# A change to a kernel

A Trainium2 kernel in raw Bass for eight cores. Each change is traced through the code before it is run; then its result is given, and at the end why.

## The inputs

From the reference program:

~~~python
kernel_name = 'mk_early_fusion_d1_tok_img768_r4_040168'
~~~

The reference program's inputs, by name, type and shape, before any split over the cores:

~~~text
x: float32 [32, 3, 128, 128]
txt: float32 [32, 77, 192]
L0_tok_conv_w: float32 [192, 3, 16, 16]
L0_tok_conv_b: float32 [192]
L0_tok_pos_table: float32 [1024, 192]
L0_attn_w_norm1: float32 [192]
L0_attn_W_in: float32 [384, 192]
L0_attn_W_gate: float32 [384, 192]
L0_attn_W_xproj: float32 [128, 384]
L0_attn_W_dt: float32 [384, 96]
L0_attn_b_dt: float32 [384]
L0_attn_A_log: float32 [384, 16]
L0_attn_D_skip: float32 [384]
L0_attn_W_out: float32 [192, 384]
L0_attn_w_ffn_norm: float32 [192]
L0_attn_W_up: float32 [512, 192]
L0_attn_W_gate_ffn: float32 [512, 192]
L0_attn_W_down: float32 [192, 512]
L0_ffn_ln1_g: float32 [192]
L0_ffn_ln1_b: float32 [192]
L0_ffn_in_w: float32 [576, 192]
L0_ffn_in_b: float32 [576]
L0_ffn_out_w: float32 [192, 192]
L0_ffn_out_b: float32 [192]
L0_ffn_mlp_w1: float32 [192, 768]
L0_ffn_mlp_b1: float32 [768]
L0_ffn_mlp_w2: float32 [768, 192]
L0_ffn_mlp_b2: float32 [192]
L0_ffn_ln2_g: float32 [192]
L0_ffn_ln2_b: float32 [192]
L0_ffn_gate_w: float32 [4, 192]
L0_ffn_gate_b: float32 [4]
L0_ffn_exp_w1: float32 [4, 192, 768]
L0_ffn_exp_b1: float32 [4, 768]
L0_ffn_exp_w2: float32 [4, 768, 192]
L0_ffn_exp_b2: float32 [4, 192]
~~~

## The kernel

This version passes the check below. Parts that the changes do not touch are left out, as marked.

~~~python
import concourse.bass as bass
import numpy as np
from concourse import mybir
from contextlib import ExitStack
ALU = mybir.AluOpType
ACT = mybir.ActivationFunctionType
AX = mybir.AxisListType
F32 = mybir.dt.float32
F32R = mybir.dt.float32r
NCORES = 8
BATCH, C_IN, IMG, PATCH = 32, 3, 128, 16
B = BATCH // NCORES
SIDE = IMG // PATCH
NP, NTXT = SIDE * SIDE, 77
L = NP + NTXT
E = 192
E1 = E - 128
KC = C_IN * PATCH * PATCH // 128
GB = 2
G = B // GB
N = GB * L
TILES = [(t, min(128, N - t)) for t in range(0, N, 128)]
NT = len(TILES)
DI, S, R = 384, 16, 96
MD = DI // 128
HF = 512
MF = HF // 128
H, HD = 12, E // 12
HP = 64
MH = H * HP // 128
MQ = 2 * E // 128
LE = L + 1
HID, NEXP = 768, 4
MM = HID // 128
EW = 2 * HID + MM * E
LH = [(0, 71), (71, 70)]
VW = 2 * HD
# ... lines 38 to 45 stand in the diff
LN_EPS, RMS_EPS = 1e-5, 1e-6
ROOTS = [2, 1, 2, 1]
VEC = {}
for _name, _w in (("w1n", 2), ("wfn", 2), ("g1", 2), ("b1", 2), ("g2", 2), ("b2", 2), ("bdt", MD),
                  ("alog", MD * S), ("dsk", MD), ("mb1", MM), ("eb1", NEXP * MM), ("kone", 1)):
    VEC[_name] = (sum(w for _, w in VEC.values()), _w)
VW_ALL = sum(w for _, w in VEC.values())
# ... lines 53 to 59 stand in the diff
PE_, ACT_, DVE_, POOL_ = "pe", "act", "dve", "pool"
def in_order(text):
# ... lines 62 to 64 left out
        group, kind = name.split(".")
# ... lines 66 to 73 left out
class Rings:
    def __init__(self):
        self.at, self.tenant, self.sums = [0, 0], [None] * 8, {}
    def next(self, unit):
        kind, g, k = unit
# ... lines 79 to 82 left out
        at = self.at[ring] + self.at[ring] % n
        bank = (0 if ring else 4) + at % 4
        return bank, [u for u in dict.fromkeys(self.tenant[bank:bank + n]) if u]
    def take(self, unit):
        kind, g, k = unit
        bank, before = self.next(unit)
# ... lines 89 to 98 left out
        return bank, before
def place_banks():
    rings = Rings()
# ... lines 102 to 109 stand in the diff
        "B.S*2 A.m1 B.S A.m2 B.S*2 A.m2 B.S*2 A.m2 B.mt B.pl B.S2*2 A.tr B.S2*2 A.gate B.mt A.e1*3 A.cbt A.e1*2 "
        "A.b2*3 A.e1 B.ctx A.e1*2 B.sum A.e1*4 B.pl A.eo B.S2*2 A.eo*2 B.S2*2 A.e1*4 B.ctx A.e1*2 B.sum A.eo*2 "
# ... lines 112 to 127 stand in the diff
        "B.norm A.ow*3 B.scale B.x3 B.qp*3 B.S*4 A.m2 B.S*2 A.m2 B.S*2 A.m2 A.norm B.pl A.scale A.xs A.gate A.top "
        "A.cbt A.b2*3 B.sum B.pl A.w1 A.eo*3 A.w1 B.sum A.eo*2 B.ow*3 A.eo B.m2*3 B.norm A.eo B.scale A.eo*2 B.xs "
# ... lines 130 to 136 stand in the diff
        self.sem, self.per = sem, per
    def at(self, g, k=None):
        return g * self.per + (self.per if k is None else k)
class Chain:
    def __init__(self, signal, eng):
        self.rises, self.eng, self.k = signal, eng, 0
    def link(self, ins):
# ... lines 144 to 158 stand in the diff
        def sb(name, *shape, dtype=F32):
            return ctx.enter_context(nc.sbuf_tensor(name, list(shape), dtype))
        def sbs(name, *shape):
            return [sb(f"{name}_{g}", *shape) for g in range(G)]
        def signal(name, per):
            return Signal(ctx.enter_context(nc.semaphore(name)), per)
        def norms(name, per):
            return [signal(f"{name}_{k}", per) for k in range(5)]
        W = {n: sb("w_" + n, 128, *WEIGHTS[n]) for n in WEIGHTS}
        ew_at = nc.sbuf_base
        ew = sb("ew", 128, 2, EW)
        vec = sb("vec", 128, VW_ALL)
        ident = sb("ident", 128, 128)
        mb2 = sb("mb2", 128, E)
        eb2 = sb("eb2", NEXP, E)
        earlier = sb("earlier", 128, NEXP, NEXP)
        negA = sb("negA", 128, MD * S)
        half = sb("half", 128, 2, NT)
        place = sb("place", 2 * H, MH, 128, dtype=F32R)
        split = sb("split", 128, 4, 128, dtype=F32R)
        pick = sb("pick", 128, 128)
        h0n, h0, xa, hn = (sbs(n, 128, NT, E) for n in ("h0n", "h0", "xa", "hn"))
        acc2 = h0n
# ... lines 182 to 184 left out
        scans_at = nc.sbuf_base
        zu, dt, acc = (sbs(n, 128, MD, N) for n in ("zu", "dt", "acc"))
# ... lines 187 to 191 left out
        cl = gf[:, 0:MD, :]
# ... lines 193 to 202 left out
        cxT = sb("cxT", 128, MC, N)
# ... lines 204 to 213 left out
        def aligned(place):
            return -(-place // 32) * 32
        def at(place, name, *shape, dtype=F32R):
            return nc.alloc_sbuf_tensor_at(name, list(shape), dtype, offset=place)
# ... lines 218 to 232 stand in the diff
        early = pT[:, :, :].rearrange("p a l -> p (a l)")
        cw = cut(early, 0, KC, E)
        halves = [slice(0, KC // 2), slice(KC // 2, KC)]
# ... lines 236 to 247 stand in the diff
        s_load = {n: signal(f"weights_in_{n}", 0) for n in LOADS}
        s_memset, s_negA, s_posb = signal("memsets_done", 0), signal("negA_ready", 0), signal("positions_ready", 0)
        s_set = {n: signal(f"scaled_{n}", 0) for n in ("front", "ffn", "attn")}
        s_conv, e_conv = signal("conv_done", 1), signal("conv_evac", 1)
# ... lines 252 to 258 stand in the diff
        s_whi, s_wlo = signal("first_layer_upper", NEXP), signal("first_layer_lower", NEXP)
        s_w2hi, s_w2lo = signal("second_layer_upper", NEXP), signal("second_layer_lower", NEXP)
        s_glo = signal("expert1_lower", NEXP * MM)
        s_mv = [signal(f"moments_{k}", n) for k, n in enumerate(ROOTS)]
# ... lines 263 to 274 stand in the diff
        s_gu, s_tg, e_gu = signal("gate_up_done", MF), signal("ffn_tanh", MF), signal("gate_up_evac", MF)
        s_wd, e_wd = signal("down_done", NT), signal("down_evac", NT)
# ... lines 277 to 284 left out
        s_sum, s_ctx = signal("row_sums_spread", GB), signal("ctx_divided", GB)
# ... lines 286 to 292 left out
        s_e1, e_e1 = signal("expert1_done", NEXP * MM), signal("expert1_evac", NEXP * MM)
        s_e2, e_e2 = signal("expert2_done", NEXP * NT), signal("expert2_evac", NEXP * NT)
# ... lines 295 to 301 stand in the diff
        def hold(eng, name):
            eng.sem_inc(s_past[name].sem, 1)
        def tok(view):
# ... lines 305 to 307 left out
        def padded(slot):
            return slot.rearrange("p (m b l) -> p m b l", m=MD, b=GB)[:, :, :, 1:LP]
        def bx_in_psum():
            return P[:, BXB:BXB + 2, :].rearrange("p k n -> p (k n)")[:, 0:NPAD]
# ... lines 312 to 317 stand in the diff
        def loads_of(g, x):
            return x + 1 + 2 * g if g == 0 or x >= 2 else NEXP
# ... lines 320 to 323 left out
        def _(sp):
            def load(names, sem):
                for n in names:
                    dst = {"vec": vec[:], "ident": ident[:], "place": place0[0:2 * H], "split": split0, "pick": pick[:],
                           "mb2": mb2[:], "eb2": eb2[:], "earlier": earlier[:]}
                    sp.dma_start(dst[n] if n in dst else W[n][:], dram[n]).then_inc(sem.sem, 16)
            def expert_weights(x, slot):
                first_layer(x, slot)
                second_layer(x, slot)
            def first_layer(x, slot):
                sp.dma_start(ew[:, slot, 0:2 * HID], dram["ew"][x, :, 0:2 * HID]).then_inc(s_ew[slot].sem, 16)
            def second_layer(x, slot):
                sp.dma_start(ew[:, slot, 2 * HID:EW], dram["ew"][x, :, 2 * HID:EW]).then_inc(s_ew2[slot].sem, 16)
            for s_half, slabs in zip(s_first, halves):
                sp.dma_start(cw[:, slabs, :], dram["cw"][:, slabs, :]).then_inc(s_half.sem, 16)
                sp.dma_start(xp[0][:, slabs, :], dram["patches"][0][:, slabs, :]).then_inc(s_half.sem, 16)
# ... lines 340 to 362 stand in the diff
                sp.wait_ge(s_rows.sem, s_rows.at(g))
                for j in range(S * g, S * g + S):
                    if j >= NBC:
# ... lines 366 to 371 stand in the diff
                    first_layer((slot + 2 + 2 * g) % NEXP, slot)
                for slot in range(2):
                    sp.wait_ge(s_e2.sem, s_e2.at(g, NT * (slot + 1)))
                    second_layer((slot + 2 + 2 * g) % NEXP, slot)
# ... lines 376 to 382 stand in the diff
            mm = nc.tensor.matmul
            def bank_of(item):
                bank, before = PLACES[item]
                for kind, g, k in before:
                    if kind == "y":
# ... lines 388 to 399 stand in the diff
            def tile_out(g, t, bank, lhs, rhs, done, slabs):
                t0, rows = TILES[t]
                for j, (kt, krows) in enumerate(slabs):
                    last = mm(P[0:rows, bank, 0:E], lhs[0:krows, kt, t0:t0 + rows], rhs[0:krows, kt, :],
                              start=(j == 0), stop=(j == len(slabs) - 1))
                last.then_inc(done.sem, 1)
# ... lines 406 to 410 left out
            for item in ORDER[PE_]:
                kind, g, k = item
                bank = bank_of(item)
                if kind == "conv":
                    if g:
                        pe.wait_ge(s_xp.sem, 16)
                    for kt in range(KC):
                        if g == 0 and kt % (KC // 2) == 0:
                            pe.wait_ge(s_first[kt // (KC // 2)].sem, 32)
                        last = mm(P[:, bank, 0:E], xp[g][:, kt, :], cw[:, kt, :], start=(kt == 0), stop=(kt == KC - 1))
                    last.then_inc(s_conv.sem, 1)
# ... lines 422 to 450 stand in the diff
                    last.then_inc(s_xpj.sem, 1)
                elif kind == "dt":
                    if k == 0:
                        pe.wait_ge(e_xpj.sem, e_xpj.at(g))
                    mm(P[:, bank, 0:N], W["wdt"][:, 0, 128 * k:128 * k + 128], xd[g][:, :], start=True, stop=True
                       ).then_inc(s_dtp.sem, 1)
                elif kind == "sum_s":
# ... lines 458 to 465 stand in the diff
                    if k == 0:
                        pe.wait_ge(e_y.sem, e_y.at(g))
                        pe.wait_ge(s_load["ffn"].sem, 16 * len(LOADS["ffn"]))
                    tile_out(g, k, bank, acc[g], W["wout"], s_wo, [(j, 128) for j in range(MD)])
                elif kind == "gu":
                    if k == 0:
                        pe.wait_ge(e_tr[1].sem, e_tr[1].at(g))
                        pe.wait_ge(s_set["ffn"].sem, 1)
                    k2(bank, W["wgf"], k, hT[g])
                    k2(bank + 1, W["wup"], k, hT[g]).then_inc(s_gu.sem, 1)
                elif kind == "dn":
                    if k == 0:
                        pe.wait_ge(e_gu.sem, e_gu.at(g))
# ... lines 479 to 482 left out
                        pe.wait_ge(s_set["attn"].sem, 3)
                        pe.wait_ge(s_load["attn"].sem, 16 * len(LOADS["attn"]))
                    k2(bank, W["wqk"], k, hT[g]).then_inc(s_qp.sem, 1)
# ... lines 486 to 559 left out
                        pe.wait_ge(s_load["mlp"].sem, 16 * len(LOADS["mlp"]))
# ... lines 561 to 599 left out
                elif kind == "eo":
# ... lines 601 to 611 left out
                    t0, rows = TILES[t]
                    for m in range(MM):
# ... lines 614 to 617 left out
                        last = mm(P[0:rows, bank, 0:E], lo, w_hi, start=False, stop=(m == MM - 1))
                    last.then_inc(s_e2.sem, 1)
        @block.scalar
        def _(act):
# ... lines 622 to 628 stand in the diff
                kind, g, k = item
                bank = PLACES[item][0] if item in PLACES else None
                if kind == "tr":
# ... lines 632 to 637 stand in the diff
                        if scale:
                            kw["scale"] = V(scale, slab, rows)
                        if bias:
# ... lines 641 to 643 left out
                    if k == 4:
                        act.wait_ge(s_hc.sem, G * S)
                        for slab, r, to in ((0, slice(0, 128), x_hi), (1, slice(0, E1), x_lo), (1, slice(E1, 128), x_hi)):
                            A(to[g][r, slab, :], P[r, bank + slab, 0:N], ACT.Identity,
                              scale=vec[r, VEC["g2"][0] + slab:VEC["g2"][0] + slab + 1],
                              bias=vec[r, VEC["b2"][0] + slab:VEC["b2"][0] + slab + 1]).then_inc(e_x.sem, 1)
                        r = slice(E1, 128)
                        A(x_all[g][r, :], P[r, bank + 1, 0:N], ACT.Identity,
                          scale=vec[r, VEC["g2"][0] + 1:VEC["g2"][0] + 2],
                          bias=vec[r, VEC["b2"][0] + 1:VEC["b2"][0] + 2]).then_inc(e_x.sem, 1)
                elif kind == "w2":
# ... lines 655 to 658 left out
                    A(second_hi[slot][:, :, :], expert(k)[1], ACT.Copy).then_inc(s_w2hi.sem, 1)
                elif kind == "w1":
                    j, slot = NEXP * g + k, k % 2
                    act.wait_ge(s_ew[slot].sem, 16 * (j // 2 + 1))
                    if j == 0:
                        act.wait_ge(s_h.sem, G * S)
                        act.wait_ge(s_add.sem, s_add.at(G - 1))
# ... lines 666 to 699 stand in the diff
                elif kind == "qp":
                    act.wait_ge(s_qp.sem, s_qp.at(g, k + 1))
                    A(qk_hi[:, k, :], P[:, bank, 0:N], ACT.Identity).then_inc(s_hi.sem, 1)
                elif kind == "qk":
# ... lines 704 to 706 left out
                    A(dst[:, m, :, 0:L], tok(P[:, bank, 0:N]), ACT.Identity, **kw).then_inc(e_qk.sem, 1)
                elif kind == "v":
                    n = LH[k % 2][1]
                    act.wait_ge(s_v.sem, s_v.at(g, k + 1))
                    A(vaug[0:n, k, :].rearrange("p (h w) -> p h w", w=VW)[:, :, 0:HD],
                      P[0:n, bank, 0:E].rearrange("p (h w) -> p h w", w=HD), ACT.Copy).then_inc(e_v.sem, 1)
                elif kind == "mt":
                    act.wait_ge(s_mt.sem, s_mt.at(g, k + 1))
                    A(mT[:, 0:L], P[0:2 * H, bank, 0:L], ACT.Copy).then_inc(e_mt.sem, 1)
                elif kind == "S2":
# ... lines 717 to 720 left out
                    src = P[0:n, bank:bank + 2, 0:3 * LE].rearrange("p a (c l) -> p a c l", l=LE)
# ... lines 722 to 744 left out
        def _(dve):
# ... lines 746 to 828 left out
            T.tensor_tensor(posb, posb, convb, ALU.add).then_inc(s_posb.sem, 1)
            for item in ORDER[DVE_]:
                kind, g, k = item
                bank = PLACES[item][0] if item in PLACES else None
# ... lines 833 to 851 stand in the diff
                elif kind == "scale" and k == 1:
# ... lines 853 to 855 left out
                elif kind == "norm" and k == 2:
                    dve.wait_ge(e_wd.sem, e_wd.at(g))
# ... lines 858 to 899 left out
                elif kind == "z":
                    dve.wait_ge(s_tanh.sem, s_tanh.at(g, k + 1))
# ... lines 902 to 914 stand in the diff
                        dve.wait_ge(s_u.sem, s_u.at(g))
                    dve.wait_ge(s_bc[j % NBC].sem, 16 * (j // NBC + 1))
                    if j:
                        dve.wait_ge(s_h.sem, j)
                    T.tensor_tensor(padded(bx_in_psum()),
                                    toks(zu[g][:, :, :]), b_or_c(j, 0), ALU.mult).then_inc(s_bx.sem, 1)
                elif kind == "rec":
                    j = S * g + k
                    dve.wait_ge(s_bx.sem, j + 1)
                    dve.wait_ge(s_ab.sem, MD * (j + 1))
                    if j >= NRING:
                        dve.wait_ge(s_add.sem, j - NRING + 1)
# ... lines 927 to 937 stand in the diff
                        ins = scaled(xa[g], h0n[g], g, 0, 2, t)
                    ins.then_inc(s_x1.sem, 1)
                elif kind == "x3":
                    dve.wait_ge(s_sc[2].sem, s_sc[2].at(g))
                    for t in range(NT):
                        ins = scaled(xa[g], h0[g], g, 2, 2, t)
                    ins.then_inc(s_x3.sem, 1)
# ... lines 945 to 948 left out
                elif kind == "gu":
# ... lines 950 to 953 left out
                    T.tensor_tensor(v, v, P[:, bank + 1, 0:N], ALU.mult).then_inc(e_gu.sem, 1)
# ... lines 955 to 962 left out
                elif kind == "S":
# ... lines 964 to 968 left out
                    src = P[0:n, bank:bank + 2, 0:3 * LE].rearrange("p a (c l) -> p a c l", l=LE)[:, :, :, 0:L]
                    T.tensor_reduce(dst, src, AX.X, ALU.max, negate=True).then_inc(e_S.sem, 1)
# ... lines 971 to 975 left out
                elif kind == "pl":
                    dve.wait_ge(s_nm.sem, s_nm.at(g, k + 1))
                    v = qr[:, :, k, 0:L].rearrange("p (h m) l -> p h m l", h=2)
                    T.tensor_tensor(v, v.bitcast(F32),
                                    P[:, bank:bank + 2, 0:3 * LE].rearrange("p h (m l) -> p h m l", l=LE)[:, :, :, 0:L],
# ... lines 981 to 989 stand in the diff
                    plus_psum(g, k, bank, xa[g], s_ow, e_ow)
# ... lines 991 to 1018 left out
        def _(pool):
            Q = nc.gpsimd
            def inverse_roots(g, k):
                sm, n = sms[k > 0][g], ROOTS[k]
                pool.wait_ge(s_mv[k].sem, s_mv[k].at(g))
                Q.tensor_tensor(sm[:, 2:2 + n, :], sm[:, 0:n, :], half[:, 0:n, :], ALU.pow).then_inc(s_sc[k].sem, 1)
            pool.wait_ge(s_memset.sem, MEMSETS)
            for kind, g, k in ORDER[POOL_]:
                if kind == "norm":
# ... lines 1028 to 1032 left out
                    elif k == 3:
                        for t, (t0, rows) in enumerate(TILES):
                            Q.tensor_tensor(acc2[g][0:rows, t, :], h0[g][0:rows, t, :], hn[g][0:rows, t, :], ALU.add
                                            ).then_inc(s_h1x.sem, 1)
# ... lines 1037 to 1055 stand in the diff
                    for t, (t0, rows) in enumerate(TILES):
                        pool.wait_ge(e_ow.sem, e_ow.at(g, t + 1))
                        Q.tensor_tensor(hn[g][0:rows, t, :], xa[g][0:rows, t, :], mb2[0:rows, :], ALU.add
                                        ).then_inc(s_x5b.sem, 1)
def layouts(np, i):
# ... lines 1061 to 1066 left out
    def cols(v, k):
# ... lines 1068 to 1072 left out
    A, F = "L0_attn_", "L0_ffn_"
# ... lines 1074 to 1078 left out
    wqk = bias_row(inw[:2 * E].T, inb[:2 * E])
    split = np.zeros((4, 32, 2, HP), np.float32)
    for kind, parts in enumerate(((0, 1), (2,), (0, 2), (1,))):
# ... lines 1082 to 1089 left out
    place = np.zeros((2, H, MH, 128), np.float32)
# ... lines 1091 to 1103 left out
         "win": tiles(w[A + "W_in"].T), "wgate": tiles(w[A + "W_gate"].T), "wxp": tiles(w[A + "W_xproj"].T),
         "wdt": tiles(w[A + "W_dt"].T), "wout": tiles(w[A + "W_out"].T), "wgf": tiles(w[A + "W_gate_ffn"].T),
         "wup": tiles(w[A + "W_up"].T), "wdn": tiles(w[A + "W_down"].T),
         "wqk": tiles(wqk), "split": np.tile(split.reshape(4, 32, 128).transpose(1, 0, 2), (4, 1, 1)),
# ... lines 1108 to 1117 left out
         "ident": np.eye(128), "earlier": np.tile(np.tril(np.ones((NEXP, NEXP)), -1), (128, 1, 1))}
# ... lines 1119 to 1124 left out
    arrays, dram = [{} for _ in range(NCORES)], {}
    for name, a in layouts(np, inputs).items():
        split = name in ("patches", "txt")
# ... lines 1128 to 1131 left out
        dram[name] = nc.dram_tensor("in_" + name, shape, F32, kind="ExternalInput").ap()
# ... lines 1133 to 1136 left out
~~~

## The check

Each version is built for the chip and then run in the instruction-level simulator with its race detector on. The run must end, and the outputs must be finite and agree with the reference within bounds. A version can fail by a data race, a semaphore race, a deadlock, NaN or inf, wrong values, a read of memory that it has not written, or a refusal by the build. The simulator fills memory that was never written with NaN and refuses most reads of bytes that still belong to an earlier tile.

## Change 1, to the kernel above

~~~diff
--- before.py
+++ after.py
@@ -38,8 +38,9 @@
 MC = H * VW // 128
 LP = L + 1
 NPAD = MD * GB * LP
+BLOCKS = [(l0, min(128 // GB, L - l0)) for l0 in range(0, L, 128 // GB)]
 YB = 2
-YW = MD * N // YB
+SPLIT = BLOCKS[0][1]
 NABAR, NRING, NBC, NGE = 3, 4, 4, 2
 BXB = 2
 SPC = 30.0
@@ -53,7 +54,7 @@
 WEIGHTS = {"win": (2, DI), "wgate": (2, DI), "wxp": (MD, 128), "wdt": (1, DI), "wout": (MD, E),
            "wgf": (2, HF), "wup": (2, HF), "wdn": (MF, E), "wqk": (2, 2 * E),
            "wv": (2, E), "wo": (MC, E), "mw1": (2, HID), "mw2": (MM, E), "gw": (2, NEXP)}
-LOADS = {"front": ["vec", "ident", "win", "wgate", "wxp", "wdt"],
+LOADS = {"first": ["vec", "ident"], "z": ["win", "wgate"], "xp": ["wxp", "wdt"],
          "ffn": ["wout", "wgf", "wup", "wdn"],
          "attn": ["place", "split", "wqk", "wv", "wo", "pick", "mb2"],
          "mlp": ["mw1", "mw2", "gw", "eb2", "earlier"]}
@@ -102,8 +103,8 @@
     return {u: rings.take(u) for u in ORDER[PE_]}
 ORDER = {
     PE_: in_order(
-        "A.conv B.conv A.tr A.z*3 B.tr A.xp B.z A.dt*3 B.z*2 B.xp A.sum_s*2 B.dt A.sum_s B.dt A.sum_s B.dt "
-        "A.sum_s*12 A.wout*3 B.sum_s*2 A.tr B.sum_s A.gu*2 B.sum_s A.gu*2 B.sum_s*2 A.dn*3 B.sum_s*3 A.tr A.qp*3 "
+        "A.conv B.conv A.tr A.z*3 B.tr A.xp A.dt*3 B.z*2 A.sum_s B.z A.sum_s*3 B.xp A.sum_s*2 B.dt A.sum_s B.dt "
+        "A.sum_s B.dt A.sum_s*8 A.wout*3 B.sum_s*2 A.tr B.sum_s A.gu*2 B.sum_s A.gu*2 B.sum_s*2 A.dn*3 B.sum_s*3 A.tr A.qp*3 "
         "A.v A.qk B.sum_s A.qk*5 B.sum_s A.qk*4 B.sum_s A.qk*2 A.v*2 A.S A.v B.sum_s A.S*2 B.sum_s A.S*5 A.mt "
         "A.pl B.sum_s A.mt A.S2*2 B.sum_s A.S2*2 A.pl B.wout*3 A.ctx A.S2*4 B.tr A.sum B.gu*4 A.ctx B.dn A.sum "
         "B.dn*2 A.ow*3 A.tr B.tr A.m1 B.qp*3 B.v B.qk*2 A.m1 B.qk*4 A.m1 B.qk*5 A.m1 B.qk B.v*2 B.S B.v A.m1 "
@@ -112,16 +113,16 @@
         "B.ow*3 A.eo B.tr A.e1*2 B.m1*6 A.e1*2 B.m2*3 A.e1*2 A.eo*3 B.tr A.eo B.gate A.eo B.e1*6 B.cbt A.eo "
         "B.b2*3 B.e1*6 B.eo*3 B.e1*6 B.eo*3 B.e1*6 B.eo*6"),
     ACT_: in_order(
-        "A.tr A.z*3 B.tr A.acc A.xp B.z A.dt*3 A.dtend B.z*2 A.dec B.acc A.dec*5 B.xp A.dec B.dt A.dec B.dt*2 "
-        "A.dec B.dtend A.dec*7 B.dec*6 A.tr B.dec A.gu B.dec A.gu B.dec A.gu*2 B.dec*3 A.tr B.dec A.qp*3 B.dec "
+        "A.tr A.z*3 B.tr A.xp A.dt*3 A.dtend A.dec*2 B.z*2 A.dec*2 B.z A.dec B.acc A.dec B.xp A.dec*2 B.dt A.dec B.dt "
+        "A.dec B.dt A.dec B.dtend A.dec A.setup A.dec A.setup A.dec*3 B.dec*6 A.tr B.dec A.gu B.dec A.gu B.dec A.gu*2 B.dec*3 A.tr B.dec A.qp*3 B.dec "
         "A.qk A.v A.qk*5 B.dec A.qk*4 B.dec A.qk*2 A.v*3 A.mt*2 A.S2*2 A.w1 A.S2*2 A.w1 A.ctx A.S2*4 B.tr B.gu*4 "
         "A.ctx A.tr B.tr A.m1 B.qp*3 B.v B.qk*2 A.m1 B.qk*4 A.m1 B.qk*5 A.m1 B.qk B.v*3 A.m1*2 B.mt B.S2*2 A.tr "
         "B.S2*2 B.mt A.gate A.e1*6 B.ctx A.e1*5 A.w1 A.e1 B.S2*2 A.w1 B.S2*2 A.e1*4 B.ctx A.e1*2 B.tr A.e1*2 "
         "B.m1*6 A.e1*4 B.tr B.w2 B.gate B.e1*6 B.w2 B.e1*4 B.w1 B.e1*5 B.w1 B.e1*3 B.w2 B.e1*6 B.w2"),
     DVE_: in_order(
-        "A.conv B.conv A.norm A.scale A.x1 B.norm B.x1 B.scale A.z*3 B.z A.dtend B.z*2 A.bx A.rec A.bx A.rec A.bx "
-        "A.rec A.bx A.rec A.bx A.rec A.bx A.rec A.bx A.rec A.bx A.rec A.bx A.rec A.bx A.rec A.bx A.rec A.bx A.rec "
-        "A.bx A.rec A.bx A.rec A.bx A.rec A.bx A.rec B.dtend B.bx A.y B.rec B.bx A.wout*3 B.rec B.bx A.norm "
+        "A.conv A.norm A.scale B.conv A.x1 B.norm B.x1 B.scale A.z*3 A.dt*3 A.dtend A.bx A.rec A.bx B.z A.rec A.bx B.z "
+        "A.rec A.bx A.rec A.bx B.z A.rec A.bx A.rec A.bx A.rec A.bx A.rec A.bx A.rec A.bx A.rec A.bx A.rec "
+        "A.bx A.rec A.bx A.rec A.bx A.rec A.bx A.rec B.dtend A.bx A.rec A.bx A.rec B.bx B.rec B.bx A.y B.rec B.bx A.wout*3 B.rec B.bx A.norm "
         "A.scale B.rec B.bx B.rec B.bx B.rec B.bx A.gu B.rec B.bx A.gu*2 B.rec B.bx A.gu A.dn B.rec B.bx A.dn*2 "
         "B.rec B.bx A.norm A.x3 A.scale B.rec B.bx B.rec B.bx A.qp*3 B.rec B.bx B.rec B.bx B.rec B.bx A.S B.rec "
         "B.bx A.S*7 B.rec A.pl B.y A.w1 A.pl B.wout A.w1 B.wout*2 B.norm B.scale A.sum B.gu*4 B.dn A.sum B.dn*2 "
@@ -130,7 +131,7 @@
         "A.eo B.gate B.w2 A.eo B.top B.gl*3 B.cbt B.gl*3 A.eo B.b2*3 B.w2 B.gl*4 B.eo B.w1 B.eo B.gl*2 B.eo "
         "B.gl*3 B.w1 B.eo B.gl B.eo B.gl*2 B.eo B.w2 B.gl*5 B.eo B.gl B.w2 B.eo*5"),
     POOL_: in_order(
-        "A.norm B.norm A.setup*2 A.hc*16 B.hc*2 A.norm B.hc*7 A.norm B.hc*7 B.norm*2 A.x5 A.norm B.x5 B.norm")}
+        "A.norm B.norm A.acc A.hc*16 B.hc*2 A.norm B.hc*7 A.norm B.hc*7 B.norm*2 A.x5 A.norm B.x5 B.norm")}
 PLACES = place_banks()
 class Signal:
     def __init__(self, sem, per):
@@ -144,15 +145,8 @@
         self.k += 1
         ins.then_inc(self.rises.sem, 1)
         self.eng.wait_ge(self.rises.sem, self.k)
-def pieces(row, n):
-    done = 0
-    while done < n:
-        t, r = divmod(row + done, 128)
-        step = min(n - done, 128 - r)
-        yield t, r, step, done
-        done += step
 MEMSETS = 16
-TOKEN_LOADS = sum(len(list(pieces(L * b, NP))) + len(list(pieces(L * b + NP, NTXT))) for b in range(GB))
+TOKEN_LOADS = GB * (len(BLOCKS) - 1)
 def early_fusion_program(nc, dram, out):
     state_rows = nc.dram_tensor("state_rows", (G, 2, S, N), F32, kind="Internal").ap()
     with ExitStack() as ctx:
@@ -218,15 +212,17 @@
         parts = [("ge_hi", NGE, (MM, N), F32R), ("second_hi", 2, (MM, E), F32R), ("first_hi", 2, (2, HID), F32R),
                  ("x_hi", G, (2, N), F32R), ("x_lo", G, (2, N), F32R), ("twice", G, (NT, 128), F32), ("x_all", G, (N,), F32),
                  ("combT", 1, (N,), F32), ("cs", 1, (MC, L), F32), ("gr", 1, (2, NT, NEXP * NEXP), F32)]
-        later, o = {}, aligned(scans_at)
+        later, places, o = {}, {}, aligned(scans_at)
         for name, n, shape, dtype in parts:
             later[name] = []
+            places[name] = o
             for k in range(n):
                 later[name].append(at(o, f"{name}_{k}", 128, *shape, dtype=dtype))
                 o = aligned(o + 4 * int(np.prod(shape)))
         assert o <= scans_end
         ge_hi, second_hi, first_hi, x_hi, x_lo, twice, x_all = (later[n] for n, _, _, _ in parts[:-3])
         combT, cs, gr = later["combT"][0][0:NEXP, :], later["cs"][0], later["gr"][0]
+        inverse = at(places["second_hi"], "inverse", 128, MC, L, dtype=F32)
         first_lo, second_lo = ([at(aligned(ew_at) + 4 * EW * slot + 4 * o, f"{name}_{slot}", 128, *shape) for slot in range(2)]
                                for name, o, shape in (("first_lo", 0, (2, HID)), ("second_lo", 2 * HID, (MM, E))))
         ge_lo = at(aligned(ge_at), "ge_lo", 128, NGE, MM, N)
@@ -236,12 +232,13 @@
         xp = [cut(early, KC * E + g * KC * 128, KC, 128) for g in range(G)]
         o = KC * E + G * KC * 128
         posb, convb = early[:, o:o + E], early[:, o + E:o + 2 * E]
-        cvs = [cxT[:, g, 0:E] for g in range(G)]
         rounded = ge[:, 0, :, :].rearrange("p a n -> p (a n)")
         place0, split0 = cut(rounded, 0, MH, 128), cut(rounded, MH * 128, 4, 128)
         P = ctx.enter_context(nc.psum_tensor("P", [128, 8, 512], F32))
         def V(name, i=0, rows=128):
             return vec[0:rows, VEC[name][0] + i:VEC[name][0] + i + 1]
+        def V2(name):
+            return vec[:, VEC[name][0]:VEC[name][0] + VEC[name][1]]
         s_past = {n: signal("past_wait_" + n, 0) for n in ("pe", "dve")}
         s_first = [signal(f"first_patches_in_{half}", 0) for half in range(2)]
         s_xp, s_pos = signal("patches_in", 0), signal("positions_in", 0)
@@ -252,7 +249,7 @@
         s_h0 = [signal(f"tokens_in_{g}", 0) for g in range(G)]
         s_rows = signal("state_rows_out", 16)
         s_bc = [signal(f"bc_in_{r}", 0) for r in range(NBC)]
-        s_out = signal("out_written", 16 * NT)
+        s_out = signal("out_written", 16 * NT * GB)
         s_norm, s_tr, e_tr = norms("normalised", NT), norms("transposed", 1), norms("transposed_evac", 2)
         e_x = signal("expert_input_evac", 4)
         s_twice, s_xlo = signal("second_slab_twice", NT), signal("expert_input_lower", 2)
@@ -263,12 +260,15 @@
         s_sc = norms("scales", 1)
         s_zg, s_tanh, e_z = signal("z_gate_done", MD), signal("z_tanh", MD), signal("z_evac", MD)
         s_xpj, e_xpj = signal("xproj_done", 1), signal("xproj_evac", 1)
-        s_dtp, s_dtx = signal("dt_done", MD), signal("dt_and_its_size", 2 * MD)
-        s_sp = signal("softplus_log", 1)
-        s_acc0, s_u = signal("acc_init", MD), signal("u_ready", 1)
+        s_dtp = signal("dt_done", MD)
+        s_dtb = [signal(f"dt_biased_{g}", 0) for g in range(G)]
+        s_dta = signal("dt_size", MD)
+        s_sp, s_dt = signal("softplus_log", MD), signal("dt_ready", MD)
+        s_acc0 = [signal(f"acc_init_{g}", 0) for g in range(G)]
+        s_u = signal("u_ready", MD)
         s_ab = signal("abar_ready", S * MD)
         s_bx, s_h, s_hc = signal("bx", S), signal("h", S), signal("hc", S)
-        s_add, e_y = signal("y_added", S), signal("y_evac", YB)
+        s_add, e_y = signal("y_added", S), signal("y_evac", len(BLOCKS))
         s_wo, e_wo, s_x1 = signal("wout_done", NT), signal("wout_evac", NT), signal("x1_again", 1)
         s_x3, s_ghi = signal("x3_again", 1), signal("expert1_upper", NEXP * MM)
         s_h0w = signal("h0_plus_x2", NT)
@@ -295,7 +295,7 @@
         s_ew = [signal(f"expert_first_layer_in_{r}", 0) for r in range(2)]
         s_ew2 = [signal(f"expert_second_layer_in_{r}", 0) for r in range(2)]
         c_dve, c_act = signal("dve_chain", 0), signal("act_chain", 0)
-        EVACUATED = {"conv": e_conv, "z": e_z, "xp": e_xpj, "dt": s_dtx, "wout": e_wo, "gu": e_gu, "dn": e_wd,
+        EVACUATED = {"conv": e_conv, "z": e_z, "xp": e_xpj, "wout": e_wo, "gu": e_gu, "dn": e_wd,
                      "qp": s_lo, "qk": e_qk, "v": e_v, "S": e_S, "mt": e_mt, "pl": e_nm, "S2": e_S2, "ctx": e_cx,
                      "sum": s_ctx, "ow": e_ow, "m1": e_m1, "m2": e_m2, "gate": s_mx, "cbt": e_cbT, "b2": e_b2,
                      "e1": e_e1, "eo": e_e2, "y": e_y}
@@ -312,6 +312,12 @@
         def b_or_c(j, part):
             row = bc[:, j % NBC, part * N:part * N + N]
             return tok(row).unsqueeze(1).to_broadcast([128, MD, GB, L])
+        def own(view, t):
+            l0, n = BLOCKS[t]
+            return view.rearrange("p (b l) -> p b l", b=GB)[:, :, l0:l0 + n]
+        def by_block(view, t):
+            t0, rows = TILES[t]
+            return view[:, t0:t0 + rows].rearrange("p (b l) -> p b l", b=GB)
         def expert(x):
             slot = ew[:, x % 2, :]
             return cut(slot, 0, 2, HID), cut(slot, 2 * HID, MM, E)
@@ -340,23 +346,16 @@
             sp.dma_start(posb, dram["pos"]).then_inc(s_pos.sem, 16)
             sp.dma_start(convb, dram["cb"]).then_inc(s_pos.sem, 16)
             sp.dma_start(xp[1], dram["patches"][1]).then_inc(s_xp.sem, 16)
-            front = LOADS["front"]
-            for g, (before, between) in enumerate(((front[:0], front[:2]), (front[2:4], front[4:]))):
-                load(before, s_load["front"])
+            for g, stage in enumerate(("z", "xp")):
                 for b in range(GB):
-                    for t, r, n, done in pieces(L * b + NP, NTXT):
-                        sp.dma_start(h0n[g][r:r + n, t, :], dram["txt"][GB * g + b, done:done + n, :]
-                                     ).then_inc(s_h0[g].sem, 16)
-                load(between, s_load["front"])
-                sp.wait_ge(e_conv.sem, e_conv.at(g))
-                for b in range(GB):
-                    for t, r, n, done in pieces(L * b, NP):
-                        sp.dma_start(h0n[g][r:r + n, t, :], cvs[g][NP * b + done:NP * b + done + n, :]
-                                     ).then_inc(s_h0[g].sem, 16)
-            for stage in ("ffn", "attn", "mlp"):
+                    for t, (l0, n) in enumerate(BLOCKS):
+                        if t:
+                            sp.dma_start(h0n[g][n * b:n * b + n, t, :], dram["txt"][GB * g + b, l0 - NP:l0 - NP + n, :]
+                                         ).then_inc(s_h0[g].sem, 16)
+                if g == 0:
+                    load(LOADS["first"], s_load["first"])
                 load(LOADS[stage], s_load[stage])
-            expert_weights(0, 0)
-            expert_weights(1, 1)
+            load(LOADS["ffn"], s_load["ffn"])
             for g in range(G):
                 sp.wait_ge(e_xpj.sem, e_xpj.at(g))
                 sp.dma_start(state_rows[g].rearrange("a s n -> (a s) n"), xd[g][R:R + 2 * S, :]).then_inc(s_rows.sem, 16)
@@ -366,6 +365,14 @@
                         sp.wait_ge(s_hc.sem, j - NBC + 1)
                     sp.dma_start(bc[:, j % NBC, :].rearrange("p (a n) -> p a n", a=2),
                                  state_rows[g, :, j % S, :].partition_broadcast(128)).then_inc(s_bc[j % NBC].sem, 16)
+                    if j == NBC - 1:
+                        load(LOADS["attn"], s_load["attn"])
+                    elif j == NBC + 1:
+                        load(LOADS["mlp"], s_load["mlp"])
+                    elif j == NBC + 3:
+                        expert_weights(0, 0)
+                    elif j == NBC + 5:
+                        expert_weights(1, 1)
             for g in range(G):
                 for slot in range(2):
                     sp.wait_ge(s_e1.sem, s_e1.at(g, MM * (slot + 1)))
@@ -376,7 +383,10 @@
             for g in range(G):
                 for t, (t0, rows) in enumerate(TILES):
                     sp.wait_ge(e_e2.sem, e_e2.at(g, (NEXP - 1) * NT + t + 1))
-                    sp.dma_start(out[g, t0:t0 + rows, :], acc2[g][0:rows, t, :]).then_inc(s_out.sem, 16)
+                    l0, n = BLOCKS[t]
+                    for b in range(GB):
+                        sp.dma_start(out[g, L * b + l0:L * b + l0 + n, :], acc2[g][n * b:n * b + n, t, :]
+                                     ).then_inc(s_out.sem, 16)
             sp.wait_ge(s_out.sem, s_out.at(G - 1))
         @block.tensor
         def _(pe):
@@ -388,12 +398,15 @@
                         pe.wait_ge(e_y.sem, e_y.at(g))
                     elif kind == "bx":
                         pe.wait_ge(s_h.sem, s_h.at(g))
+                    elif kind == "dt":
+                        pe.wait_ge(s_dtb[g].sem, k + 1)
+                        pe.wait_ge(s_dta.sem, s_dta.at(g, k + 1))
                     elif kind == "tr":
                         pe.wait_ge(e_tr[k].sem, e_tr[k].at(g))
                         if k == 4:
                             pe.wait_ge(e_x.sem, e_x.at(g))
                     else:
-                        pe.wait_ge(EVACUATED[kind].sem, EVACUATED[kind].at(g, 2 * (k + 1) if kind == "dt" else k + 1))
+                        pe.wait_ge(EVACUATED[kind].sem, EVACUATED[kind].at(g, k + 1))
                         if kind == "e1" and g == G - 1:
                             pe.wait_ge(s_ghi.sem, s_ghi.at(0, k + 1))
                 return bank
@@ -422,29 +435,31 @@
                 elif kind == "tr":
                     src = xa[g] if k in (3, 4) else hn[g]
                     if g == 0 and k == 0:
-                        pe.wait_ge(s_load["front"].sem, 16 * len(LOADS["front"]))
+                        pe.wait_ge(s_load["first"].sem, 16 * len(LOADS["first"]))
                     for t, (t0, rows) in enumerate(TILES):
                         if k == 3:
                             pe.wait_ge(e_ow.sem, e_ow.at(g, t + 1))
                         else:
                             pe.wait_ge(s_norm[k].sem, s_norm[k].at(g, t + 1))
                         hold(pe, "pe")
-                        nc.tensor.transpose(P[:, bank, t0:t0 + rows], src[0:rows, t, 0:128], ident[0:rows, 0:rows])
+                        to = (own if k in (0, 2) else by_block)(P[:, bank, 0:N], t)
+                        nc.tensor.transpose(to, src[0:rows, t, 0:128], ident[0:rows, 0:rows])
                         if k == 4:
                             pe.wait_ge(s_twice.sem, s_twice.at(g, t + 1))
                             hold(pe, "pe")
                         second = twice[g][0:rows, t, :] if k == 4 else src[0:rows, t, 128:E]
-                        last = nc.tensor.transpose(P[0:128 if k == 4 else E1, bank + 1, t0:t0 + rows], second,
-                                                   ident[0:rows, 0:rows])
+                        to = (own if k in (0, 2) else by_block)(P[0:128 if k == 4 else E1, bank + 1, 0:N], t)
+                        last = nc.tensor.transpose(to, second, ident[0:rows, 0:rows])
                     last.then_inc(s_tr[k].sem, 1)
                 elif kind == "z":
                     if k == 0:
                         pe.wait_ge(e_tr[0].sem, e_tr[0].at(g))
-                        pe.wait_ge(s_set["front"].sem, 1)
+                        pe.wait_ge(s_load["z"].sem, 16 * len(LOADS["z"]))
                     k2(bank, W["win"], k, hT[g])
                     k2(bank + 1, W["wgate"], k, hT[g]).then_inc(s_zg.sem, 1)
                 elif kind == "xp":
                     pe.wait_ge(e_z.sem, e_z.at(g))
+                    pe.wait_ge(s_load["xp"].sem, 16 * len(LOADS["xp"]))
                     for kt in range(MD):
                         last = mm(P[:, bank, 0:N], W["wxp"][:, kt, :], zu[g][:, kt, :], start=(kt == 0),
                                   stop=(kt == MD - 1))
@@ -458,8 +473,8 @@
                     j = S * g + k
                     pe.wait_ge(s_hc.sem, j + 1)
                     h = ring[:, j % NRING, :].rearrange("p (a l) -> p a l", l=LP)
-                    for i in range(YB):
-                        last = mm(P[:, bank + i, 0:YW], ident[:, :], h[:, YW // L * i:YW // L * (i + 1), 1:LP],
+                    for i, cols in enumerate((slice(1, 1 + SPLIT), slice(1 + SPLIT, LP))):
+                        last = mm(P[:, bank + i, 0:MD * GB * (cols.stop - cols.start)], ident[:, :], h[:, :, cols],
                                   start=(k == 0), stop=(k == S - 1))
                     last.then_inc(s_add.sem, 1)
                 elif kind == "wout":
@@ -622,7 +637,7 @@
             chain = Chain(c_act, act)
             def A(out_, in_, func, **kw):
                 return nc.scalar.activation(out_, in_, func, **kw)
-            act.wait_ge(s_load["front"].sem, 16 * len(LOADS["front"]))
+            act.wait_ge(s_load["first"].sem, 16 * len(LOADS["first"]))
             A(negA[:], vec[:, VEC["alog"][0]:VEC["alog"][0] + MD * S], ACT.Exp).then_inc(s_negA.sem, 1)
             act.wait_ge(s_memset.sem, MEMSETS)
             for item in ORDER[ACT_]:
@@ -632,6 +647,8 @@
                     dst = xmT[g] if k == 4 else hT[g]
                     scale = {0: "w1n", 1: "wfn", 2: "g1", 4: "g2"}.get(k)
                     bias = {2: "b1", 4: "b2"}.get(k)
+                    if g == 0 and k == 0:
+                        act.wait_ge(s_set["front"].sem, 1)
                     act.wait_ge(s_tr[k].sem, s_tr[k].at(g))
                     for slab, rows in ((0, 128), (1, E1)):
                         kw = {}
@@ -666,34 +683,49 @@
                     A(first_hi[slot][:, :, :], expert(k)[0], ACT.Copy).then_inc(s_whi.sem, 1)
                 elif kind == "z":
                     act.wait_ge(s_zg.sem, s_zg.at(g, k + 1))
-                    A(zu[g][:, k, :], P[:, bank + 1, 0:N], ACT.Tanh, scale=0.5).then_inc(s_tanh.sem, 1)
+                    A(zu[g][:, k, :], P[:, bank + 1, 0:N], ACT.Tanh).then_inc(s_tanh.sem, 1)
                 elif kind == "xp":
                     act.wait_ge(s_xpj.sem, s_xpj.at(g, k + 1))
                     A(xd[g][:, :], P[:, bank, 0:N], ACT.Copy).then_inc(e_xpj.sem, 1)
                 elif kind == "dt":
                     act.wait_ge(s_dtp.sem, s_dtp.at(g, k + 1))
                     if g and k == 0:
-                        act.wait_ge(s_u.sem, s_u.at(g - 1))
-                    A(dt[g][:, k, :], P[:, bank, 0:N], ACT.Identity, bias=V("bdt", k)).then_inc(s_dtx.sem, 1)
-                    A(cl[:, k, :], P[:, bank, 0:N], ACT.Abs, bias=V("bdt", k)).then_inc(s_dtx.sem, 1)
+                        act.wait_ge(s_dt.sem, s_dt.at(g - 1))
+                    A(cl[:, k, :], P[:, bank, 0:N], ACT.Abs, bias=V("bdt", k)).then_inc(s_dta.sem, 1)
+                    if g:
+                        A(dt[g][:, k, :], P[:, bank, 0:N], ACT.Identity, bias=V("bdt", k)).then_inc(s_dtb[g].sem, 1)
                 elif kind == "acc":
                     act.wait_ge(e_z.sem, e_z.at(g))
                     for m in range(MD):
-                        A(acc[g][:, m, :], zu[g][:, m, :], ACT.Copy, scale=V("dsk", m)).then_inc(s_acc0.sem, 1)
+                        for t in range(NT):
+                            ins = A(by_block(acc[g][:, m, :], t), own(zu[g][:, m, :], t), ACT.Copy, scale=V("dsk", m))
+                        ins.then_inc(s_acc0[g].sem, 1)
                 elif kind == "dtend":
-                    act.wait_ge(s_dtx.sem, s_dtx.at(g))
-                    chain.link(A(cl, cl, ACT.Exp, scale=-1.0))
-                    A(cl, cl, ACT.Ln, bias=1.0).then_inc(s_sp.sem, 1)
+                    act.wait_ge(s_dta.sem, s_dta.at(g))
+                    for m in range(MD):
+                        ins = A(cl[:, m, :], cl[:, m, :], ACT.Exp, scale=-1.0)
+                    chain.link(ins)
+                    for m in range(MD):
+                        A(cl[:, m, :], cl[:, m, :], ACT.Ln, bias=1.0).then_inc(s_sp.sem, 1)
                 elif kind == "dec":
                     j = S * g + k
                     if k == 0:
-                        act.wait_ge(s_u.sem, s_u.at(g))
                         act.wait_ge(s_negA.sem, 2)
                     if j >= NABAR:
                         act.wait_ge(s_h.sem, j - NABAR + 1)
                     for m in range(MD):
+                        if k == 0:
+                            act.wait_ge(s_dt.sem, s_dt.at(g, m + 1))
                         A(padded(abar[:, j % NABAR, :])[:, m, :, :], tok(dt[g][:, m, :]), ACT.Exp,
                           scale=negA[:, m * S + k:m * S + k + 1]).then_inc(s_ab.sem, 1)
+                elif kind == "setup" and k == 0:
+                    act.wait_ge(s_load["ffn"].sem, 16 * len(LOADS["ffn"]))
+                    A(W["wup"][:], W["wup"][:], ACT.Copy, scale=0.5).then_inc(s_set["ffn"].sem, 1)
+                elif kind == "setup":
+                    act.wait_ge(s_load["attn"].sem, 16 * len(LOADS["attn"]))
+                    A(W["wqk"][:, :, 0:E], W["wqk"][:, :, 0:E], ACT.Copy, scale=HD ** -0.5).then_inc(s_set["attn"].sem, 1)
+                    A(place[:], place0[0:2 * H], ACT.Copy).then_inc(s_set["attn"].sem, 1)
+                    A(split[:], split0, ACT.Copy).then_inc(s_set["attn"].sem, 1)
                 elif kind == "gu":
                     act.wait_ge(s_gu.sem, s_gu.at(g, k + 1))
                     A(gf[:, k, :], P[:, bank, 0:N], ACT.Tanh, scale=0.5).then_inc(s_tg.sem, 1)
@@ -833,19 +865,20 @@
                 if kind == "conv":
                     dve.wait_ge(s_posb.sem, 1)
                     dve.wait_ge(s_conv.sem, s_conv.at(g))
-                    T.tensor_tensor(cvs[g], P[:, bank, 0:E], posb, ALU.add).then_inc(e_conv.sem, 1)
+                    T.tensor_tensor(h0n[g][:, 0, :], P[:, bank, 0:E], posb, ALU.add).then_inc(e_conv.sem, 1)
                 elif kind == "norm" and k == 0:
+                    dve.wait_ge(e_conv.sem, e_conv.at(g))
                     dve.wait_ge(s_h0[g].sem, 16 * TOKEN_LOADS)
                     moments(h0n[g], g, 0)
+                    if g == 0:
+                        dve.wait_ge(s_load["first"].sem, 16 * len(LOADS["first"]))
+                        T.tensor_scalar(V2("w1n"), V2("w1n"), 0.5, None, ALU.mult).then_inc(s_set["front"].sem, 1)
+                        dve.wait_ge(s_negA.sem, 1)
+                        T.tensor_scalar(negA[:], negA[:], -1.0, None, ALU.mult).then_inc(s_negA.sem, 1)
                 elif kind == "scale" and k == 0:
                     dve.wait_ge(s_sc[0].sem, s_sc[0].at(g))
                     for t in range(NT):
                         scaled(hn[g], h0n[g], g, 0, 3, t).then_inc(s_norm[0].sem, 1)
-                    if g == 0:
-                        dve.wait_ge(s_load["front"].sem, 16 * len(LOADS["front"]))
-                        T.tensor_scalar(W["win"][:], W["win"][:], 0.5, None, ALU.mult).then_inc(s_set["front"].sem, 1)
-                        dve.wait_ge(s_negA.sem, 1)
-                        T.tensor_scalar(negA[:], negA[:], -1.0, None, ALU.mult).then_inc(s_negA.sem, 1)
                 elif kind == "norm" and k == 1:
                     dve.wait_ge(e_wo.sem, e_wo.at(g))
                     moments(xa[g], g, 1)
@@ -902,13 +935,19 @@
                     v = zu[g][:, k, :]
                     T.scalar_tensor_tensor(out=v, in0=v, scalar=1.0, in1=P[:, bank, 0:N], op0=ALU.add, op1=ALU.mult
                                            ).then_inc(e_z.sem, 1)
+                elif kind == "dt":
+                    dve.wait_ge(s_dtp.sem, s_dtp.at(g, k + 1))
+                    T.tensor_scalar(dt[g][:, k, :], P[:, bank, 0:N], V("bdt", k), None, ALU.add).then_inc(s_dtb[g].sem, 1)
                 elif kind == "dtend":
-                    dve.wait_ge(s_sp.sem, s_sp.at(g))
-                    dve.wait_ge(s_dtx.sem, s_dtx.at(g))
-                    link(T.scalar_tensor_tensor(out=dt[g][:, :, :], in0=dt[g][:, :, :], scalar=0.0, in1=cl, op0=ALU.max,
-                                                op1=ALU.add))
-                    dve.wait_ge(s_acc0.sem, s_acc0.at(g))
-                    T.tensor_tensor(zu[g][:, :, :], zu[g][:, :, :], dt[g][:, :, :], ALU.mult).then_inc(s_u.sem, 1)
+                    for m in range(MD):
+                        dve.wait_ge(s_sp.sem, s_sp.at(g, m + 1))
+                        dve.wait_ge(s_dtb[g].sem, m + 1)
+                        T.scalar_tensor_tensor(out=dt[g][:, m, :], in0=dt[g][:, m, :], scalar=0.0, in1=cl[:, m, :],
+                                               op0=ALU.max, op1=ALU.add).then_inc(s_dt.sem, 1)
+                    for m in range(MD):
+                        dve.wait_ge(s_dt.sem, s_dt.at(g, m + 1))
+                        dve.wait_ge(s_acc0[g].sem, m + 1)
+                        T.tensor_tensor(zu[g][:, m, :], zu[g][:, m, :], dt[g][:, m, :], ALU.mult).then_inc(s_u.sem, 1)
                 elif kind == "bx":
                     j = S * g + k
                     if k == 0:
@@ -927,11 +966,14 @@
                     T.tensor_tensor_scan(ring[:, j % NRING, :], abar[:, j % NABAR, :], bx_in_psum(), 0.0, ALU.mult, ALU.add
                                          ).then_inc(s_h.sem, 1)
                 elif kind == "y":
-                    y = acc[g][:, :, :].rearrange("p m n -> p (m n)")
                     dve.wait_ge(s_add.sem, s_add.at(g))
-                    for i in range(YB):
-                        v = y[:, YW * i:YW * i + YW]
-                        T.tensor_tensor(v, v, P[:, PLACES["sum_s", g, 0][0] + i, 0:YW], ALU.add).then_inc(e_y.sem, 1)
+                    for t, (l0, n) in enumerate(BLOCKS):
+                        i = min(t, 1)
+                        width = (SPLIT, L - SPLIT)[i]
+                        v = acc[g][:, :, GB * l0:GB * (l0 + n)].rearrange("p m (b l) -> p m b l", b=GB)
+                        y = P[:, PLACES["sum_s", g, 0][0] + i, 0:MD * GB * width].rearrange(
+                            "p (m b l) -> p m b l", m=MD, b=GB)[:, :, :, l0 - SPLIT * i:l0 - SPLIT * i + n]
+                        T.tensor_tensor(v, v, y, ALU.add).then_inc(e_y.sem, 1)
                 elif kind == "x1":
                     dve.wait_ge(s_sc[0].sem, s_sc[0].at(g))
                     for t in range(NT):
@@ -981,9 +1023,14 @@
                                     ALU.add).then_inc(e_nm.sem, 1)
                 elif kind == "sum":
                     dve.wait_ge(s_sum.sem, s_sum.at(g, k + 1))
-                    v = cxT[:, :, L * k:L * k + L]
-                    link(T.reciprocal(v, P[:, bank, 0:MC * L].rearrange("p (a l) -> p a l", l=L)))
-                    T.tensor_tensor(v, v, cs[:, :, :], ALU.mult).then_inc(s_ctx.sem, 1)
+                    link(T.reciprocal(inverse[:, :, :], P[:, bank, 0:MC * L].rearrange("p (a l) -> p a l", l=L)))
+                    whole = SPLIT * (NT - 1)
+                    halves_of = lambda v: v[:, :, 0:whole].rearrange("p a (c l) -> p a c l", c=NT - 1)
+                    v = cxT[:, :, 0:GB * whole].rearrange("p a (c b l) -> p a c b l", c=NT - 1, b=GB)[:, :, :, k, :]
+                    T.tensor_tensor(v, halves_of(inverse), halves_of(cs), ALU.mult)
+                    n = L - whole
+                    T.tensor_tensor(cxT[:, :, GB * whole + n * k:GB * whole + n * k + n], inverse[:, :, whole:L],
+                                    cs[:, :, whole:L], ALU.mult).then_inc(s_ctx.sem, 1)
                 elif kind == "ow":
                     if k == 0:
                         dve.wait_ge(s_x3.sem, s_x3.at(g))
@@ -1037,19 +1084,18 @@
                 elif kind == "hc":
                     j = S * g + k
                     pool.wait_ge(s_h.sem, j + 1)
-                    if k < S - 1:
+                    if j < G * S - 1:
                         pool.wait_ge(s_bx.sem, j + 2)
                     v = padded(ring[:, j % NRING, :])
                     Q.tensor_tensor(v, v, b_or_c(j, 1), ALU.mult).then_inc(s_hc.sem, 1)
-                elif kind == "setup" and k == 0:
-                    pool.wait_ge(s_load["ffn"].sem, 16 * len(LOADS["ffn"]))
-                    Q.tensor_scalar(W["wup"][:], W["wup"][:], 0.5, None, ALU.mult).then_inc(s_set["ffn"].sem, 1)
-                elif kind == "setup":
-                    pool.wait_ge(s_load["attn"].sem, 16 * len(LOADS["attn"]))
-                    Q.tensor_scalar(W["wqk"][:, :, 0:E], W["wqk"][:, :, 0:E], HD ** -0.5, None, ALU.mult
-                                    ).then_inc(s_set["attn"].sem, 1)
-                    Q.tensor_copy(place[:], place0[0:2 * H]).then_inc(s_set["attn"].sem, 1)
-                    Q.tensor_copy(split[:], split0).then_inc(s_set["attn"].sem, 1)
+                elif kind == "acc":
+                    pool.wait_ge(s_load["first"].sem, 16 * len(LOADS["first"]))
+                    for m in range(MD):
+                        pool.wait_ge(e_z.sem, e_z.at(g, m + 1))
+                        for t in range(NT):
+                            ins = Q.tensor_scalar(by_block(acc[g][:, m, :], t), own(zu[g][:, m, :], t), V("dsk", m), None,
+                                                  ALU.mult)
+                        ins.then_inc(s_acc0[g].sem, 1)
                 elif kind == "x5":
                     if g == 0:
                         pool.wait_ge(s_load["attn"].sem, 16 * len(LOADS["attn"]))
~~~

### Trace

1. Hunks, in order.
 - Constants: `BLOCKS`, `SPLIT` replace `YW`.
 - `LOADS`: "front" becomes "first", "z", "xp".
 - `ORDER`: the PE, ACT, DVE and Pool queues change. `A.acc` moves to Pool, `setup` to ACT, `A.dt` is added on DVE.
 - `pieces` goes; `TOKEN_LOADS` changes.
 - `inverse` is laid at `second_hi`; `cvs` goes; `V2` is new.
 - Semaphores: `s_out`, `s_dtb`, `s_dta`, `s_sp`, `s_dt`, `s_acc0`, `s_u`, `e_y`.
 - Views `own` and `by_block`.
 - SP: token loads, later weight loads, output in blocks.
 - PE: `dt` bank wait, transposes through views, `sum_s` split.
 - ACT: `tr` wait, tanh scale, `dt`, `acc`, `dtend`, `dec`, `setup`.
 - DVE: `conv`, `norm`, `dt`, `dtend`, `y`, `sum`. Pool: `hc` wait, `acc`.

2. Blocks. L=141, 128//GB=64, so BLOCKS=(0,64),(64,64),(128,13). Times GB that is 128, 128, 26 rows, equal to TILES. Conv writes tile 0 as rows 64b+p, and text for t=1,2 reads rows 0..63 and 64..76 of 77. Per group that is 4 DMAs, and `TOKEN_LOADS = GB * (len(BLOCKS) - 1)` is 4. `norm` waits for both `e_conv` and 64. Closed. The output makes 6 DMAs per group, so `s_out.at(1)` is 192, matching.

3. Is token order consistent? Transposes 0 and 2 use `own`, giving (b l) order for the scan and attention. `acc` is written `by_block(acc...)` from `own(zu...)`, so `wout` sees block columns. `cxT` gets columns 0..255 as (c b l) and 256+13k for the tail; `ow` therefore also sees block order. Transposes 1, 3, 4 keep block order. In `sum_s` the bank widths are 6·64=384 and 6·77=462, both at most 512. `y` reads block t=1 at offset 0 and t=2 at offset 64 of the 77. Closed.

4. Halving. `T.tensor_scalar(V2("w1n"), ..., 0.5, ...)` halves hT, hence both `win` and `wgate` products; tanh loses its 0.5 and the product keeps it. ACT waits `s_set["front"]` before group 0's first transpose evacuation, and group 1's is later on that queue. DVE waits for "first" and `s_negA` before its two writes; ACT issues the `Exp` first. Closed.

5. Loads. PE waits "first" before `tr`, "z" before `z`, "xp" before `xp` (and `dt` follows it). "attn" loads at j=3, with no `s_hc` wait before it; ACT's second `setup` waits for it. "mlp" comes at j=5, after `s_hc` ≥ 2. No cycle is met here.

6. `A.dt`: ACT reads `A(cl[:, k, :], P[:, bank, 0:N], ACT.Abs, ...)` after `s_dtp`, and DVE reads `T.tensor_scalar(dt[g][:, k, :], P[:, bank, 0:N], ...)` after the same `s_dtp`. Does anything order those two reads of one bank? No line does. The Trainium skill's PSUM page says a read by ACT beside a read by DVE in one bank and quadrant is also a collision. The bytes are only read, so there is no conventional data race; the overlap is possible, not certain, since the queues may arrive at different times. PE's reuse wait covers both readers. The hazard stays open.

7. `dtend`, `acc`. `s_dt` rises per m, and DVE waits for it before reading dt back. zu is overwritten only after `s_acc0[g]` ≥ m+1, which Pool (group 0) or ACT (group 1) raises after the last of three copies. Each Q7 is strict FIFO by the skill, so the last completion covers the earlier ones. `s_u.at(g)` is 3(g+1), matching three increments. Closed.

8. Early queue order. `hc` j waits `s_bx` ≥ j+2. For j=0: DVE issues `A.bx A.rec A.bx` before the first `B.z`; met. PE has `A.sum_s` before the third `B.z`; that needs hc 0, met. ACT's `B.acc` follows 5 decs; DVE's third `B.z` follows rec 3, which needs 12 on `s_ab`; met. PE's first `B.dt` follows sum_s 5, needing rec 5 and bx 6; ACT has issued 6 decs by `B.xp`; met. ACT's A.dec sum: 2+2+1+1+2+1+1+1+1+1+3=16. PE's A.sum_s sum: 1+3+2+1+1+8=16.

9. Boundary hc 15: `if j < G*S - 1` now waits `s_bx` ≥ 17, which is B.bx 0. That bx needs `s_u.at(1)`, raised at `B.dtend`, and bc j=16, which SP issues after `s_hc` ≥ 13. `A.y` stands after it, so no cycle.

10. How many B.bx does DVE now hold? Before, the changed line had `B.dtend B.bx A.y B.rec B.bx A.wout*3 B.rec B.bx A.norm`: 3 bx, 2 rec. The untouched lines add 6 pairs, then 6 pairs and a rec, then `B.bx A.S*7 B.rec`: bx 3+6+6+1=16, rec 2+6+6+1+1=16. The new line reads `B.bx B.rec B.bx A.y B.rec B.bx A.wout*3 B.rec B.bx A.norm`: 4 bx, 3 rec. The later lines stay as they were, so the total becomes 17 of each. ACT's B.dec is still 6+1+1+1+3+1+1+1+1=16, and Pool's B.hc is 2+7+7=16.

11. What does the seventeenth do? The numbering lines of `in_order` are left out, but `k` counts occurrences everywhere it is used, so it takes k=16 and j=32. `dve.wait_ge(s_bc[j % NBC].sem, 16 * (j // NBC + 1))` asks `s_bc[0]` for 144. SP writes slot 0 for j=0,4,...,28: 8 loads, 128 in all. The wait is never met. Its rec would ask `s_ab` for 99 against 96 as well. The DVE stops before `A.S*7`, and PE then waits for `e_S`.

12. `inverse` lies over `second_hi`, in the scan area. Its writer is `sum`. The first `sum` is after `B.y` on DVE; the waits of the w2 copies stand in left-out lines. This cannot be closed here.

13. Weighing. The surplus `B.bx B.rec` stops the DVE on every schedule, given occurrence numbering. The unordered bank reads at `A.dt` come earlier but depend on overlap and on reads being counted as a conflict. The forecast is that the run hangs with DVE waiting on `s_bc[0]`.

Verdict before the run: it deadlocks (chance of passing: 25 in 100).

### Result

The version failed with a data race.

~~~text
PsumBankConflict: PSUM bank conflict (core 0): Activation READ(P) and the earlier DVE READ(P) both use PSUM bank 5, partitions 0-31, and nothing orders them: the earlier instruction is DVE instruction #53 and engine Activation is only synchronized with DVE instructions through #52.
Prior Instruction I-2671 : DVE TensorScalarPtr wait:S[dt_done]>=1 out=[dt.float32@dt_0_set:[[846, 128], [1, 282]]] in=[dt.float32@P_set+2560:[[4096, 128], [1, 282]], dt.float32@vec_set+12:[[97, 128], [1, 1]]] op0=AluOpType.add reverse0=False op1=AluOpType.bypass reverse1=False apply_transpose=False is_tensor_scalar_addr=False is_scalar_tensor_tensor=False is_tensor_tensor_scan=False negate_second_output=False  update:S[dt_biased_0]++1
Current Instruction I-2047 : ACT Activation wait:S[dt_done]>=1 out=[dt.float32@gf_set:[[1128, 128], [1, 282]]] in=[dt.float32@P_set+2560:[[4096, 128], [1, 282]], dt.float32@vec_set+12:[[97, 128], [1, 1]], 1, 0] func=ActivationFunctionType.Abs  update:S[dt_size]++1
~~~

## Trying a fix

Step 6 found this fault: for `A.dt`, DVE `TensorScalarPtr` #53 and Activation's `Abs`, known only through DVE #52, both wait `dt_done>=1` and read bank 5. The bank needs turns; `s_dta` supplies them. Step 10's surplus B pair goes too, with one A pair: 3+8+6 is 17.

~~~diff
--- before.py
+++ after.py
@@ -123,5 +123,5 @@
         "A.conv A.norm A.scale B.conv A.x1 B.norm B.x1 B.scale A.z*3 A.dt*3 A.dtend A.bx A.rec A.bx B.z A.rec A.bx B.z "
         "A.rec A.bx A.rec A.bx B.z A.rec A.bx A.rec A.bx A.rec A.bx A.rec A.bx A.rec A.bx A.rec A.bx A.rec "
-        "A.bx A.rec A.bx A.rec A.bx A.rec A.bx A.rec B.dtend A.bx A.rec A.bx A.rec B.bx B.rec B.bx A.y B.rec B.bx A.wout*3 B.rec B.bx A.norm "
+        "A.bx A.rec A.bx A.rec A.bx A.rec A.bx A.rec B.dtend A.bx A.rec B.bx A.y B.rec B.bx A.wout*3 B.rec B.bx A.norm "
         "A.scale B.rec B.bx B.rec B.bx B.rec B.bx A.gu B.rec B.bx A.gu*2 B.rec B.bx A.gu A.dn B.rec B.bx A.dn*2 "
         "B.rec B.bx A.norm A.x3 A.scale B.rec B.bx B.rec B.bx A.qp*3 B.rec B.bx B.rec B.bx B.rec B.bx A.S B.rec "
@@ -938,4 +938,5 @@
                 elif kind == "dt":
                     dve.wait_ge(s_dtp.sem, s_dtp.at(g, k + 1))
+                    dve.wait_ge(s_dta.sem, s_dta.at(g, k + 1))
                     T.tensor_scalar(dt[g][:, k, :], P[:, bank, 0:N], V("bdt", k), None, ALU.add).then_inc(s_dtb[g].sem, 1)
                 elif kind == "dtend":
~~~

DVE now reads each `A.dt` bank only after Activation's read has completed, and Activation waits there for nothing from DVE, so no cycle arises. The order string holds 16 `bx` and 16 `rec` per group, and `B.bx` still precedes `A.y`, as Pool's last `hc` of group 0 needs. The risk lies in the recount and in the left-out lines: the numbering of `in_order` and the ordering around `inverse`, where a further fault may show. Chance of passing: 66 in 100.

The patched version passed the check.

The run confirms that the patched version passes; it was not run on a chip. The added wait cures the fault and gives up the overlap of the two reads in group 0. The try's "known only through DVE #52" turns the message round: Activation was synchronized with DVE instructions through #52. No run tested the order-string hunk alone. Its counts can be read in the printed strings; what a surplus pair would do rests on the left-out numbering in `in_order`.

## Why change 1 failed

Accesses of two engines to one PSUM bank and quadrant conflict when nothing orders them, even if both only read, by the message and the Trainium skill's PSUM page. Before the change ACT made both reads in one queue; the change moved group 0's biased copy to DVE, and each reader waited only for `s_dtp`. On a chip, overlapping reads can raise the error and mostly return wrong data.

A second rule, which this run did not reach, is one of counts: each group's `bx` and `rec` must number S = 16, because their waits use `S * g + k`, given that `k` numbers the occurrences.

The trace in hindsight. Step 6 found the pair and the rule, but called the overlap "possible, not certain". Step 13 ranked it below the hang because it took the finding to depend on actual overlap and doubted that two reads count as a conflict. The detector asks only whether something orders them, and `A.dt*3` runs before any scan.

Step 10's 17 `B.bx` and 17 `B.rec` is right, but it did not count the DVE's `A.bx` and `A.rec`: 11 each in the first two lines plus 6 is also 17. So step 9's claim that `s_bx` ≥ 17 is B.bx 0 is false for this text: A's seventeenth `bx` supplies that count. Step 11's stop at 144 is neither shown nor refuted, since the run ended at the bank conflict. The patched version has 16 of each for both groups.

To carry over. When a PSUM access is moved to a second engine while the first still uses that bank and quadrant, look for an order between the two accesses, by a wait or a chain of waits. A wait of both on the same producer does not order them against each other, and this holds for two reads as for a read and a write.
